# A change to a kernel

A Trainium2 kernel in raw Bass. Each change is traced through the code before it is run; then its result is given, and at the end why.

## The inputs

From the reference program:

~~~python
kernel_name = 'mk_adaln_d2_jaxref_r8_752cd1'
~~~

The reference program's inputs, by name, type and shape:

~~~text
L0_attn_x: float32 [4, 256, 256]
L0_attn_Wq: float32 [256, 2048]
L0_attn_Wk: float32 [256, 2048]
L0_attn_Wv: float32 [256, 2048]
L0_attn_Wz: float32 [256, 2048]
L0_attn_Wa: float32 [256, 16]
L0_attn_Wb: float32 [256, 16]
L0_attn_conv_q_w: float32 [2048, 4]
L0_attn_conv_k_w: float32 [2048, 4]
L0_attn_conv_v_w: float32 [2048, 4]
L0_attn_norm_w: float32 [2048]
L0_attn_Wout: float32 [2048, 256]
L0_ffn_lut: float32 [16]
L0_ffn_gate_idx: int32 [688, 256]
L0_ffn_up_idx: int32 [688, 256]
L0_ffn_down_idx: int32 [256, 688]
L0_c: float32 [4, 256]
L0_wmod: float32 [256, 1536]
L1_attn_wq_codes: float32 [256, 2048]
L1_attn_wq_scales: float32 [8, 2048]
L1_attn_bq: float32 [2048]
L1_attn_wk_codes: float32 [256, 2048]
L1_attn_wk_scales: float32 [8, 2048]
L1_attn_bk: float32 [2048]
L1_attn_wv_codes: float32 [256, 2048]
L1_attn_wv_scales: float32 [8, 2048]
L1_attn_bv: float32 [2048]
L1_attn_wo_codes: float32 [2048, 256]
L1_attn_wo_scales: float32 [64, 256]
L1_attn_bo: float32 [256]
L1_ffn_norm_w: float32 [256]
L1_ffn_gate_w: float32 [32, 256]
L1_ffn_w13: float32 [32, 256, 256]
L1_ffn_w2: float32 [32, 128, 256]
L1_ffn_shared_gate_w: float32 [256, 128]
L1_ffn_shared_up_w: float32 [256, 128]
L1_ffn_shared_down_w: float32 [128, 256]
L1_c: float32 [4, 256]
L1_wmod: float32 [256, 1536]
~~~

## The kernel

This version passes the check below. Parts that the changes do not touch are left out, as marked.

~~~python
from contextlib import ExitStack
import concourse.bass as bass
from concourse import mybir
ALU = mybir.AluOpType
ACT = mybir.ActivationFunctionType
AX = mybir.AxisListType
F32 = mybir.dt.float32
F32R = mybir.dt.float32r
I32 = mybir.dt.int32
U32 = mybir.dt.uint32
P = 128
B, S, D = 4, 256, 256
T = B * S
KC = D // P
NT = T // P
HN = NT // 2
H, HD, TAPS = 16, 128, 4
PAD = TAPS - 1
WIDE = P + TAPS
BAND = NT * WIDE
INTER, LUT = 688, 16
MT = -(-INTER // P)
UPC = KC * INTER
LUTC = 2 * UPC + MT * D
LW = LUTC // H
LPRE, LPOST = 2 * LW, 6 * LW
LC = 336
LCH = -(-LUTC // LC)
# ... lines 29 to 42 left out
assert sorted(LATE_NTH) == list(range(WRING + AHEAD, E))
assert LW * H == LUTC and HD == P
C_ID, C_ONE, C_INV, C_STRICT, C_MASK, C_SEAM, C_COS, C_SIN, C_IOTA, C_TOK = 0, 128, 256, 384, 512, 640, 643, 899, 1155, 1187
C_SEL = 1195
C_ALL = C_SEL + 4 * NT - 1
M_CW, M_NW, M_WBA, M_BQKV, M_BO, M_RMS, M_GW = 0, 192, 208, 272, 320, 322, 324
M_ALL = 324 + KC * E
REUSED = {"moe_T": "a0_q", "moe_x_hi": "a0_k", "moe_x_lo": "a0_v", "moe_ahead": "a0_w_hi", "moe_w_hi": "a0_ssq", "moe_w_lo": "a0_ssq_s", "moe_up_0": "a0_z", "moe_up_1": "a0_S", "moe_act": "a0_A",
# ... lines 51 to 57 stand in the diff
    ctx = ExitStack()
    slot_rows = nc.dram_tensor("slot_rows", (SLOTS, ROW), F32, kind="Internal").ap()
    out_rows = nc.dram_tensor("out_rows", (T * TOPK, D), F32, kind="Internal").ap()
    sq_rows = nc.dram_tensor("sq_rows", (P, T), F32, kind="Internal").ap()
    bands = nc.dram_tensor("bands", (2, P, BAND), F32, kind="Internal").ap()
    named = {}
    def sg(name):
        name = REUSED.get(name, name)
        if name not in named:
            named[name] = ctx.enter_context(nc.semaphore(name))
        return named[name]
    def norm(tag, step, k=KC - 1):
        order = [t for t in ("n0a", "n0b", "r0", "n1a", "n1b", "n2a", "n2b", "n3a", "n4a", "n3b", "n4b")
                 if t not in {"mean": "r0 n4a n4b", "centred": "r0 n4a n4b", "scaled": "r0 n4a n4b", "out": "r0 n4a n4b", "sq": "r0",
                              "var": "r0", "std": "n0a n0b r0 n1a n1b n2a n2b"}.get(step, "").split()]
        if step in ("centred", "sq", "scaled", "out"):
            return sg("norm_" + step), order.index(tag) * KC + k + 1
        return sg("norm_" + step), order.index(tag) + 1
    def at(name, n):
        return sg(name), n + (H if name in REUSED else 0)
# ... lines 78 to 87 left out
        return sg(f"moe_w{LATE_NTH[e] % WRING}"), 16 * (LATE_NTH[e] // WRING + 2)
    def rows_back(j, n):
        return loaded_last(f"moe_xb{2 * j + n}" if j < TOPK - 1 else f"moe_w{n}")
    def scattered(e):
# ... lines 92 to 109 stand in the diff
        strict = cst[:, C_STRICT:C_STRICT + P]
        half_scale, seam = 0.5 * SCALE, cst[:, C_SEAM:C_SEAM + PAD]
        cos_t, sin_t = cst[:, C_COS:C_COS + S], cst[:, C_SIN:C_SIN + S]
        iota_e, tok_id = cst[:, C_IOTA:C_IOTA + E], cst[:, C_TOK:C_TOK + NT]
        small = sb("small", 680)
        used = [0]
        def few(n):
            v = small[:, used[0]:used[0] + n]
            used[0] += n
            assert used[0] <= 640
            return v
        mod = [few(6 * KC * B), few(6 * KC * B)]
        msgn, mabs = few(6 * KC * B), few(6 * KC * B)
        stat, rstd, neg_half = few(NT), few(NT), few(2 * NT)
        ct = [few(KC * B), few(KC * B)]
# ... lines 125 to 127 left out
        lags = few(NT * TAPS)
        ga_bo = few(KC * B)
        eps5, eps6 = few(1), few(1)
        nmax, rsum, rinv = few(8), few(8), few(8)
        lut, lut_step = few(LUT), few(PAIRS)
# ... lines 133 to 143 stand in the diff
        UW = B * (S + PAD)
        (uq, uk, uv, cq, ck, cv0, cv1, qr, kr, sqq, sqk, ze, A,
         gm0, gm1, v_tok, zo, gates, swq, swk, wh0, wh1, wz) = carve(
            UW, UW, UW, T, T, T, T, T + TAPS, T, T, T, T, BAND,
            BAND, BAND, T, T + T // 2, H * NT * TAPS, T, T, QKV, QKV, 2 * KC * P)
# ... lines 149 to 153 left out
        at_w = 3 * UW + 13 * T + T // 2 + TAPS + 3 * BAND + H * NT * TAPS
        wl0, wl1, wz_lo, w_hi0, w_hi1, wz_hi = carve(QKV, QKV, 2 * KC * P, QKV, QKV, 2 * KC * P, base=at_w, of=arena_r)
        w_lo, w_hi = [wl0, wl1], [w_hi0, w_hi1]
        wmod = [G[:, 0:KC * 6 * D], G[:, 4 * T:4 * T + KC * 6 * D]]
        ba_sb = G[0:2 * H, 6 * T:7 * T + PAD]
        n0_c, n0_sq, n0_d = [kr, sqk], [sqq, ze], [v_tok, A]
        ln_c, ln_sq, ln_b = carve(KC * T, KC * T, T)
        lv0, lv1, lb0, lb1 = carve((PAIRS - 1) * LC, (PAIRS - 1) * LC, LC, LC)
        lut_v, lut_b0 = [lv0, lv1], [lb0.bitcast(I32), lb1.bitcast(I32)]
        lut_bits = gm0[:, 0:3 * LC]
# ... lines 164 to 169 stand in the diff
        (qh0, qh1, ql0, ql1, k_h, k_l, vh0, vh1, vl0, vl1) = carve(*[T] * 10, of=arena_r)
        p0, p1 = carve(512, 512, base=10 * T)
        pt_h, pt_l = carve(4 * 512, 4 * 512, base=11 * T, of=arena_r)
        code, scl, w10, w11 = carve(QKV, QKV, QKV, QKV, base=15 * T)
        wqh0, wqh1, wql0, wql1 = carve(QK, QK, QK, QK, base=15 * T + 4 * QKV, of=arena_r)
        (wo_c,) = carve(H * D, base=15 * T + 4 * QKV + 4 * QK)
        wo_s = G[:, 12 * T:12 * T + H * D]
        hh_h, hh_l = lut_w_r[:, 0:KC * T], lut_w_r[:, KC * T:2 * KC * T]
        g_h, g_l = halves[:, 0:KC * T], halves[:, KC * T:2 * KC * T]
# ... lines 179 to 181 left out
        (xr, we0, we1, we2, we3) = carve(KC * T, EW, EW, EW, EW, base=5 * T)
        we = [we0, we1, we2, we3]
        moe_tiles = carve(*[2 * ROW] * RING, *[CAP] * 4, *[2 * D] * RING, T, D, base=10 * T)
# ... lines 185 to 188 left out
        w4, place = carve(NT * TOPK, 2 * E, base=at_x)
        e_halves = carve(*[2 * CAP] * 4, *[2 * D] * 4, base=at_x + NT * TOPK + 2 * E, of=arena_r)
        x_h, x_l, w_h, w_l = e_halves[0:2], e_halves[2:4], e_halves[4:6], e_halves[6:8]
        names = ("eq", "prod", "lg", "ex", "mk", "rank", "val", "far", "m8", "mi", "mif", "slot_f", "slot_i", "mx", "sm", "less", "nth")
        routes = carve(*[TOPK * HN * E, TOPK * HN * E, *[HN * E] * 6, HN * 8, HN * 8, HN * 8, HN * TOPK, HN * TOPK, HN, HN, HN * TOPK * TOPK, HN * TOPK] * 2,
                       E, NT * ROW, EW, base=10 * T)
        *routes, caps, xt, wsh = routes
        route = [dict(zip(names, routes[0:len(names)])), dict(zip(names, routes[len(names):]))]
        def carve_g(o, *sizes):
            v = []
            for n in sizes:
                v.append(G[:, o:o + n])
                o += n
            assert o <= H * T
# ... lines 203 to 209 left out
                return w_ahead[e - WRING]
            return we_of(before(e))
        def before(e):
            return e - 10 if e < 27 else e - 27
# ... lines 214 to 219 stand in the diff
            return v.rearrange("p (i t) -> p i t", t=n)
        def half(t, k, n):
            return t[:, k * T + n * 512:k * T + n * 512 + 512]
        def over_cols(v, n):
# ... lines 224 to 226 left out
        def modv(l, w, k, b):
            c = (w * KC + k) * B + b
# ... lines 229 to 239 left out
        def part(t, k):
            return t[:, k * 512:(k + 1) * 512]
        def part_mean_pe(pe, tag, n, at_bank):
            for k in range(KC):
                i = nc.tensor.matmul(bank(at_bank), inv_d, half(x_t, k, n), start=(k == 0), stop=(k == KC - 1))
# ... lines 245 to 255 left out
        def part_square_act(act, tag, c, sq):
            for k in range(KC):
                act.wait_ge(*norm(tag, "centred", k))
                nc.scalar.activation(part(sq, k), part(c, k), ACT.Square).then_inc(norm(tag, "sq")[0], 1)
        def part_centre_dve(dve, tag, n, c, at_bank=4):
            dve.wait_ge(*norm(tag, "mean"))
            for k in range(KC):
                nc.vector.tensor_tensor(part(c, k), half(x_t, k, n), bank(at_bank), ALU.subtract).then_inc(norm(tag, "centred")[0], 1)
# ... lines 264 to 267 left out
        def part_rstd_pool(pool, tag, n):
            pool.wait_ge(*norm(tag, "stat"))
            nc.gpsimd.tensor_tensor(rstd[:, n * HN:(n + 1) * HN], stat[:, n * HN:(n + 1) * HN], neg_half[:, 0:HN], ALU.pow)\
                .then_inc(norm(tag, "rstd")[0], 1)
# ... lines 272 to 275 left out
        def part_scale_dve(dve, tag, c_, at_bank=4):
            dve.wait_ge(*norm(tag, "spread"))
            for k in range(KC):
                nc.vector.tensor_tensor(part(c_, k), part(c_, k), bank(at_bank), ALU.mult).then_inc(norm(tag, "scaled")[0], 1)
# ... lines 280 to 306 left out
        def half_spread_pe(pe, tag, n):
            pe.wait_ge(*norm(tag, "diag"))
            nc.tensor.matmul(bank(4), ones, half(ln_b, 0, n), start=True, stop=True).then_inc(norm(tag, "spread")[0], 1)
        def half_square_act(act, tag, src, n, ready):
            for k in range(KC):
                act.wait_ge(*norm(*ready, k))
                nc.scalar.activation(half(ln_sq, k, n), half(src, k, n), ACT.Square).then_inc(norm(tag, "sq")[0], 1)
# ... lines 314 to 350 left out
        def ffn_bank(n, m, up):
            return bank((6, 7)[up] if (n, m) == (0, 1) else ((0, 3), (1, 2))[m % 2][up])
# ... lines 353 to 392 left out
        def _(sp):
# ... lines 394 to 416 left out
            def scatter(h, par):
                c = bass.ds(h * NT * TAPS, NT * TAPS)
                sp.dma_start(diagonals(par), by_tile(gates[:, c], TAPS)).then_inc(sg(f"a0_lags{par}"), 16)
# ... lines 420 to 456 left out
            sp.dma_start(lut_idx[:, LPRE:LUTC - LPOST].rearrange("p (h c) -> p h c", c=LW),
                         a["idx"].rearrange("h p c -> p h c")).then_inc(again("in_idx_b")[0], 16)
            sp.dma_start(wout[:, H * D // 2:H * D], a["w_out"][:, H * D // 2:H * D]).then_inc(sg("in_wout_b"), 16)
            sp.dma_start(lut_idx[:, LUTC - LPOST:LUTC], a["idx_post"]).then_inc(again("in_idx_c")[0], 16)
            sp.wait_ge(sg("a0_sq_rows"), 16 * H)
            sp.dma_start(sq_in, sq_rows).then_inc(again("in_sq")[0], 16)
            def load1(h):
                sp.dma_start(code, a["qkv_codes"][h]).then_inc(sg("a1_code"), 16)
# ... lines 465 to 474 stand in the diff
                    .then_inc(sg("in_wo"), 16)
            with sp.Fori(1, H) as h:
                sp.wait_ge(sg("a1_wmul"), h)
                load1(h)
# ... lines 479 to 482 left out
            sp.wait_ge(sg("attn_out"), 4 * KC)
# ... lines 484 to 493 left out
            def load_choice(j, parts=2):
                for wait in scattered(E - TOPK + j):
                    sp.wait_ge(*wait)
                for n in range(parts):
                    c = slice(n * NT // parts, (n + 1) * NT // parts)
# ... lines 499 to 522 left out
            for b in range(B):
                sp.wait_ge(sg("y_out"), KC * (b + 1))
                sp.dma_start(out.rearrange("p (k s) -> p k s", k=KC)[:, :, b * S:b * S + S],
                             x_t.rearrange("p (k s) -> p k s", k=KC)[:, :, b * S:b * S + S]).then_inc(sg("out_written"), 16)
            sp.wait_ge(sg("out_written"), 16 * B)
        @block.tensor
        def _(pe):
# ... lines 530 to 550 left out
            def by_halves(dst, w_h, w_l, x_h, x_l, start, stop):
                nc.tensor.matmul(dst, w_l, x_h, start=start, stop=False, skip_group_check=True)
                nc.tensor.matmul(dst, w_h, x_l, start=False, stop=False, skip_group_check=True)
                return nc.tensor.matmul(dst, w_h, x_h, start=False, stop=stop, skip_group_check=True)
# ... lines 555 to 575 left out
            def project_q(h, par):
# ... lines 577 to 579 left out
                if since(h, 2):
                    pe.wait_ge(sg("a0_v_tok"), h - 1)
# ... lines 582 to 591 left out
            def turn(h, hh, par, st, zq):
# ... lines 593 to 600 left out
                if 2 in st:
                    pe.wait_ge(sg("a0_sq_k"), h)
                    squared_sums(1, "k").then_inc(sg("a0_ssq"), 1)
                if 1 in st:
                    if since(h, 1):
                        pe.wait_ge(sg("a0_silu_z"), h)
                    if since(h, 2):
                        pe.wait_ge(sg("a0_on_lo"), h - 1)
# ... lines 609 to 616 left out
                if 3 in st:
# ... lines 618 to 620 left out
                    t.then_inc(sg("a0_gT"), 1)
# ... lines 622 to 659 left out
                if 1 in st:
                    pe.wait_ge(sg("a0_sq_q"), h + 1)
# ... lines 662 to 666 left out
                if 2 in st:
                    pe.wait_ge(sg("a0_A"), h)
                    pe.wait_ge(sg("a0_v_tok"), h)
                    pe.wait_ge(sg("a0_silu_z"), evens(h))
# ... lines 671 to 674 left out
                    for i in range(1, NT, 2):
                        c = (i - 1) * WIDE + P
                        m = nc.tensor.matmul(slot(1)[0:PAD, i * P:i * P + P], A[:, c:c + PAD], v_at[:, (i - 1) * P:i * P],
# ... lines 678 to 685 left out
            pe.wait_ge(sg("a0_v_tok"), H)
# ... lines 687 to 689 left out
            for m in range(KC):
                project_out(0, m, range(15, 16)).then_inc(sg("attn_out"), 1)
# ... lines 692 to 695 left out
            half_mean_pe(pe, "n1a", 0, 0)
            project_out(1, 0, range(5, 13))
            part_var_pe(pe, "n1a", fsq)
            project_out(1, 0, range(13, 16)).then_inc(sg("attn_out"), 1)
            project_out(1, 1, range(0, 4))
            part_spread_pe(pe, "n1a", fb)
# ... lines 702 to 723 stand in the diff
            pe.wait_ge(sg("lut_done"), -(-2 * UPC // LC))
            gate_up(0, 0)
            gate_up(0, 1)
            half_mean_pe(pe, "n1b", 1, 1)
            gate_up(0, 2)
            gate_up(0, 3)
            part_var_pe(pe, "n1b", fsq)
# ... lines 731 to 733 left out
            pe.wait_ge(*norm("n1b", "stat"))
            modulation(1, 5, range(6))
            part_spread_pe(pe, "n1b", fb)
            pe.wait_ge(sg("lut_done"), LCH)
            down(0)
            pe.wait_ge(*norm("n1b", "out"))
            gate_up(1, 0)
            gate_up(1, 1)
            half_mean_pe(pe, "n2a", 0, 2)
            gate_up(1, 2)
            gate_up(1, 3)
            part_var_pe(pe, "n2a", gsq)
            gate_up(1, 4)
            gate_up(1, 5)
            part_spread_pe(pe, "n2a", gb)
# ... lines 749 to 834 left out
            pe.wait_ge(sg("a1_womul"), 1)
# ... lines 836 to 887 left out
            for n in range(2):
                for m in range(KC):
                    for h in range(H):
# ... lines 891 to 893 left out
                        if h == H - 1:
                            i.then_inc(sg("attn_out"), 1)
# ... lines 896 to 975 left out
        def _(act):
# ... lines 977 to 981 left out
            def copy_ba():
                act.wait_ge(sg("ba_ps"), 1)
                nc.scalar.activation(ba_sb[:, 0:T], psum[0:2 * H, 4 * 512:4 * 512 + T], ACT.Copy).then_inc(sg("ba_sb"), 1)
# ... lines 985 to 987 left out
            def upper0(h, hh, par):
# ... lines 989 to 991 left out
                nc.scalar.activation(w_hi[par], wh[par][:, 0:QKV], ACT.Copy).then_inc(sg("a0_w_hi"), 1)
            def silu_and_tap(h, w, s, dst):
# ... lines 994 to 1006 left out
                nc.scalar.activation(by_batch(dst), by_batch(u[s])[:, :, 0:S], ACT.Copy,
                                     scale=par_in[:, bass.ds(M_CW + (w * H + h) * TAPS, 1)]).then_inc(sg("a0_tap_" + s), 1)
            def lut_act(c):
                o, n = lut_cols(c)
                act.wait_ge(sg("lut_b0"), c + 1)
                if c >= 2:
                    act.wait_ge(sg("lut_done"), c - 1)
                for p in range(1, PAIRS):
                    i = nc.scalar.activation(lut_v[c % 2][:, (p - 1) * LC:(p - 1) * LC + n], lut_b0[c % 2][:, 0:n], ACT.Identity,
                                             bias=lut[:, 2 * p:2 * p + 1], scale=lut_step[:, p:p + 1])
                i.then_inc(sg("lut_v"), 1)
                act.wait_ge(sg("lut_bits"), c + 1)
                nc.scalar.activation(lut_w[:, o:o + n], lut_b0[c % 2][:, 0:n], ACT.Identity, bias=lut[:, 0:1],
                                     scale=lut_step[:, 0:1]).then_inc(sg("lut_v0"), 1)
            def turn(h, hh, par, st, zq):
                if 3 in st:
                    act.wait_ge(sg("a0_o"), h - 1)
                    act.wait_ge(sg("a0_rqk"), h - 1)
                    for i in range(NT):
                        m = nc.scalar.activation(G[:, bass.ds((h - 2) * T + i * P, P)], slot(1)[:, i * P:i * P + P], ACT.Copy,
                                                 scale=rqk[par][:, i:i + 1])
                        if i == NT // 2 - 1:
                            m.then_inc(sg("a0_on_lo"), 1)
                    m.then_inc(sg("a0_on"), 1)
                    act.wait_ge(sg("a0_on"), h - 1)
                    if is_last(h, H + 1):
                        act.wait_ge(sg("a0_sq_rows"), 16 * (H - 1))
                    nc.scalar.activation(v_tok, G[:, bass.ds(h * T - KC * T, T)], ACT.Square).then_inc(sg("a0_sqo"), 1)
                if 4 in st:
                    upper0(h + 1, hh + par, 1 - par)
                if 1 in st:
                    if par == 0:
                        act.wait_ge(sg("a0_wz"), 32 * (hh + 1))
                        nc.scalar.activation(wz_hi, wz, ACT.Copy).then_inc(sg("a0_wz_hi"), 1)
# ... lines 1041 to 1045 left out
                if 3 in st:
                    act.wait_ge(sg("a0_gT"), h - 1)
# ... lines 1048 to 1057 left out
                if 1 in st:
# ... lines 1059 to 1062 left out
                    if since(h, 2):
                        act.wait_ge(sg("a0_gT"), h - 1)
# ... lines 1065 to 1067 left out
                    i.then_inc(sg("a0_silu_z"), 1)
                if is_last(h):
                    lut_act(0)
                if 2 in st:
                    act.wait_ge(sg("a0_vT"), h)
                    if since(h, 2) and not is_last(h):
                        act.wait_ge(sg("a0_sq_rows"), 16 * (h - 1))
                    act.wait_ge(sg("a0_rqk"), h)
                    for i in range(NT):
                        c = slice(i * P, i * P + P)
                        m = nc.scalar.activation((v_last if is_last(h) else v_tok)[:, c], slot(0)[:, c], ACT.Copy,
                                                 scale=rqk[1 - par][:, NT + i:NT + i + 1])
                    m.then_inc(sg("a0_v_tok"), 1)
                if is_last(h):
                    lut_act(1)
# ... lines 1083 to 1087 left out
            for n in range(2):
                for k in range(KC):
                    act.wait_ge(*norm(("n0a", "n0b")[n], "out", k))
                    nc.scalar.activation(half(hh_h, k, n), half(h_t, k, n), ACT.Copy).then_inc(sg("in_hi"), 1)
# ... lines 1092 to 1095 left out
            lut_act(3)
            lut_act(4)
            act.wait_ge(*norm("r0", "spread"))
            nc.scalar.activation(rb, psum[:, 4 * 512:4 * 512 + T], ACT.Copy).then_inc(sg("rms_sb"), 1)
# ... lines 1100 to 1107 stand in the diff
                if s >= 2:
                    act.wait_ge(sg("f_h"), s - 1)
                nc.scalar.activation(sgb[s % 2][0:r, :], ffn_bank(n, m, 0)[0:r, :], ACT.Silu).then_inc(sg("f_silu"), 1)
            def upper_in(n):
                for k in range(KC):
                    act.wait_ge(*norm(("n2a", "n2b")[n], "out", k))
                    nc.scalar.activation(half(g_h, k, n), half(h_t, k, n), ACT.Copy).then_inc(sg("in_hi"), 1)
# ... lines 1115 to 1133 stand in the diff
            upper_in(1)
            def turn1(h, hh, par, st):
                old = 1 - par
                def expo(b):
# ... lines 1138 to 1143 left out
                    for i in range(2):
                        e = nc.scalar.activation(prob[b % 2][:, i * S:i * S + S], bank(4 + b % 2)[:, i * S:i * S + S], ACT.Exp,
# ... lines 1146 to 1148 left out
                def pt_upper(b):
                    act.wait_ge(sg("a1_T"), 4 * (h - 1) + b + 1)
                    nc.scalar.activation(pt_h[:, b * 512:b * 512 + 512], bank(6 + b % 2), ACT.Copy).then_inc(sg("a1_pt_hi"), 1)
# ... lines 1152 to 1172 left out
                if 1 in st:
                    act.wait_ge(sg("a1_v"), h + 1)
                    nc.scalar.activation(v_h[par], slot(0) if since(h, 1) else slot(3), ACT.Copy).then_inc(sg("a1_hi"), 1)
# ... lines 1176 to 1191 left out
            def shared_silu(n):
                act.wait_ge(*at("moe_sh_up", 2 * n + 1))
                nc.scalar.activation(half(sgs, 0, n), bank(n), ACT.Silu).then_inc(sg("moe_sh_silu"), 1)
# ... lines 1195 to 1202 left out
            nc.scalar.activation(wov_t[0:E, :], psum[0:E, 6 * 512:6 * 512 + T], ACT.Copy).then_inc(sg("moe_wov_sb"), 1)
            def rows_e(e):
# ... lines 1205 to 1207 left out
                nc.scalar.activation(x_h[e % 2], bank(e % 2), ACT.Copy).then_inc(sg("moe_x_hi"), 1)
            def weights_e(e):
# ... lines 1210 to 1212 left out
                nc.scalar.activation(w_h[e % 2], we_of(e)[:, 0:2 * D], ACT.Copy).then_inc(sg("moe_w_hi"), 1)
# ... lines 1214 to 1223 left out
            for e in range(E):
# ... lines 1225 to 1229 left out
                if e % 2:
# ... lines 1231 to 1234 left out
                    nc.scalar.activation(eo[e % RING], bank(7), ACT.Copy).then_inc(sg("moe_eo_1"), 1)
# ... lines 1236 to 1239 left out
            for t in range(NT):
                o = t * TOPK * D
                act.wait_ge(*rows_back(0, t // HN))
                nc.scalar.activation(o4[:, o:o + D], o4[:, o:o + D], ACT.Copy, scale=w4[:, t * TOPK:t * TOPK + 1])\
                    .then_inc(sg("moe_scaled"), 1)
        @block.vector
        def _(dve):
            def modulation(l, at_bank, ws, ps, base):
# ... lines 1248 to 1251 left out
                dve.wait_ge(done, base + 1)
# ... lines 1253 to 1260 left out
                dve.wait_ge(done, base + 2)
                if GA in ws:
# ... lines 1263 to 1266 left out
                    dve.wait_ge(done, base + 3)
# ... lines 1268 to 1271 left out
                    dve.wait_ge(done, base + 4)
# ... lines 1273 to 1303 left out
            def gates_by_lag():
# ... lines 1305 to 1308 left out
                nc.vector.tensor_scalar(lags, ones[:, 0:NT * TAPS], half_scale, None, ALU.mult).then_inc(sg("a_sb"), 1)
# ... lines 1310 to 1336 left out
            def lut_dve(c):
# ... lines 1338 to 1340 left out
                if c:
                    dve.wait_ge(sg("lut_done"), c)
# ... lines 1343 to 1357 left out
                i.then_inc(sg("lut_done"), 1)
            def turn(h, hh, par, st, zq):
# ... lines 1360 to 1378 left out
                if 3 in st:
                    dve.wait_ge(sg("a0_on"), h - 1)
                    z = sz[1 - zq][par]
                    nc.vector.tensor_tensor(z, G[:, bass.ds((h - 2) * T, T)], z, ALU.mult).then_inc(sg("a0_g"), 1)
# ... lines 1383 to 1389 left out
                if is_last(h):
                    dve.wait_ge(sg("in_idx"), 32)
                    dve.wait_ge(sg("a0_rs_k"), H)
# ... lines 1393 to 1397 left out
                if 1 in st:
                    if par == 0:
                        dve.wait_ge(sg("a0_wz_hi"), hh + 1)
                        nc.vector.tensor_tensor(wz_lo, wz, wz_hi.bitcast(F32), ALU.subtract).then_inc(sg("a0_wz_lo"), 1)
# ... lines 1402 to 1408 left out
                if 2 in st:
# ... lines 1410 to 1413 left out
                    half = 6 * WIDE
# ... lines 1415 to 1427 left out
            def attn_half(n):
                dve.wait_ge(sg("rms_sb"), 1)
                for k in range(KC):
                    dve.wait_ge(sg("attn_out"), KC * n + k + 1)
                    nc.vector.tensor_tensor(part(fc, k), out_bank(n, k), rb[:, n * 512:n * 512 + 512], ALU.mult).then_inc(sg("y"), 1)
                dve.wait_ge(sg("y"), KC * (n + 1))
                residual_half(dve, n, GA, lambda k: part(fc, k))
                dve.wait_ge(sg("x_new"), KC * (n + 1))
            def ffn_half(n):
                for k in range(KC):
                    dve.wait_ge(sg("f_down"), KC * n + k + 1)
                residual_half(dve, n, GB, lambda k: bank(6 + k))
                dve.wait_ge(sg("x_new"), KC * (n + 3))
            def product_f(n, m):
                r, s = min(P, INTER - m * P), n * MT + m
                dve.wait_ge(sg("f_u"), s + 1)
                dve.wait_ge(sg("f_silu"), s + 1)
                nc.vector.tensor_tensor(hsb[0:r, m * 512:m * 512 + 512], ffn_bank(n, m, 1)[0:r, :], sgb[s % 2][0:r, :], ALU.mult)\
                    .then_inc(sg("f_h"), 1)
            def lower_in(n):
                for k in range(KC):
# ... lines 1449 to 1454 stand in the diff
            dve.wait_ge(sg("rms_sum"), 1)
            nc.vector.tensor_scalar(stat, stat, 1.0 / (H * HD), 1e-6, ALU.mult, ALU.add).then_inc(norm("r0", "stat")[0], 1)
            lut_dve(3)
# ... lines 1458 to 1462 left out
            part_centre_dve(dve, "n1a", 0, fc)
            lut_dve(6)
            part_stat_dve(dve, "n1a", 0)
            lut_dve(7)
            part_diag_dve(dve, "n1a", 0, fb)
# ... lines 1468 to 1498 stand in the diff
            part_centre_dve(dve, "n2b", 1, gc)
            part_stat_dve(dve, "n2b", 1)
            part_diag_dve(dve, "n2b", 1, gb)
            part_modulate_dve(dve, "n2b", 1, 1, gc, SA, CA)
            lower_in(1)
            def turn1(h, hh, par, st):
                old = 1 - par
                def peak(b):
# ... lines 1507 to 1509 left out
                    nc.vector.tensor_reduce(m, by_tile(bank(4 + b % 2), S), AX.X, ALU.max).then_inc(sg("a1_max"), 1)
                    dve.wait_ge(sg("a1_max"), n + 1)
                    nc.vector.tensor_scalar(m, m, -SCALE, None, ALU.mult).then_inc(sg("a1_nmax"), 1)
                def normed(b):
# ... lines 1514 to 1517 left out
                    for i in range(2):
                        p = prob[b % 2][:, i * S:i * S + S]
                        m = nc.vector.tensor_scalar(p, p, rinv[:, 2 * b + i:2 * b + i + 1], None, ALU.mult)
                    m.then_inc(sg("a1_norm"), 1)
                def lower(n, dst, src, upper, bias=None):
                    dve.wait_ge(sg("a1_hi"), 3 * h + n)
                    if bias is None:
# ... lines 1525 to 1584 left out
            def normed_half(n):
                for k in range(KC):
                    dve.wait_ge(sg("attn_out"), 2 * KC + KC * n + k + 1)
# ... lines 1588 to 1594 left out
            def scaled_half(n):
                dve.wait_ge(*at("moe_xt_ps", 2 * n + 2))
                half_diag_dve(dve, ("n4a", "n4b")[n], n, scale4)
                for k in range(KC):
                    nc.vector.tensor_tensor(half(xr, k, n), half(xr, k, n), bank(4), ALU.mult).then_inc(sg("xrn"), 1)
            def chosen_half(n):
# ... lines 1601 to 1629 left out
                nc.vector.tensor_tensor(by_tile(xt.bitcast(I32), ROW)[:, n * HN:(n + 1) * HN, D:ROW], by_tile(r["rank"], E),
                                        over_cols(tok4[:, n * HN:(n + 1) * HN], E), ALU.add).then_inc(sg("moe_dst"), 1)
                dve.wait_ge(*at("moe_dst", n + 1))
# ... lines 1633 to 1660 left out
            def shared_half(n):
                dve.wait_ge(*at("moe_sh_up", 2 * n + 2))
                dve.wait_ge(*at("moe_sh_silu", n + 1))
                nc.vector.tensor_tensor(half(aas, 0, n), bank(2 + n), half(sgs, 0, n), ALU.mult).then_inc(sg("moe_sh_act"), 1)
            def added_half(n):
                for k in range(KC):
                    dve.wait_ge(*at("moe_sh_down", 2 * n + k + 1))
                    nc.vector.tensor_tensor(half(y0, k, n), bank(2 * k + n), half(h_t, k, n), ALU.add).then_inc(sg("moe_y0"), 1)
# ... lines 1669 to 1682 left out
            def rows_e(e):
# ... lines 1684 to 1686 left out
                nc.vector.tensor_tensor(x_l[e % 2], bank(e % 2), x_h[e % 2].bitcast(F32), ALU.subtract).then_inc(sg("moe_x_lo"), 1)
# ... lines 1688 to 1728 left out
            def choice_added(j, t):
                rows = o4[:, t * TOPK * D:(t + 1) * TOPK * D]
                dve.wait_ge(*rows_back(j, t // HN))
                if j == 1:
                    dve.wait_ge(*at("moe_scaled", t + 1))
# ... lines 1734 to 1753 left out
        def _(pool):
# ... lines 1755 to 1758 left out
            nc.gpsimd.memset(ba_sb[:, T:T + PAD], 0.0).then_inc(sg("ba_sb"), 1)
# ... lines 1760 to 1762 left out
            nc.gpsimd.memset(qr[:, T:T + TAPS], 0.0).then_inc(sg("pool_set"), 1)
# ... lines 1764 to 1767 left out
            def turn(h, hh, par, st):
                if 3 in st:
                    pool.wait_ge(sg("a0_sqo"), h - 1)
                    if since(h, 3):
                        pool.wait_ge(sg("a0_sq_rows"), 16 * (h - 2))
                    nc.gpsimd.dma_start(sq_rows, v_tok, accum_op=ALU.add).then_inc(sg("a0_sq_rows"), 16)
# ... lines 1774 to 1778 left out
                if 1 in st:
                    for s in "qk":
                        pool.wait_ge(sg("a0_rc_" + s), h + 1)
                        pool.wait_ge(sg("a0_rs_" + s), h + 1)
                        for to, of in ((0, 64), (64, 0)):
                            nc.gpsimd.dma_start(rot[s][to:to + 64, :], sw[s][of:of + 64, :], accum_op=ALU.add)\
# ... lines 1785 to 1788 left out
            part_rstd_pool(pool, "n1a", 0)
            def weights(h, par):
                pool.wait_ge(sg("a1_code"), 80 * (h + 1))
                if since(h, 2):
                    pool.wait_ge(sg("a1_v"), h - 1)
                nc.gpsimd.tensor_tensor(w1[par], code, scl, ALU.mult).then_inc(sg("a1_wmul"), 1)
            def weights_lower(h, par):
# ... lines 1796 to 1810 stand in the diff
                    weights_lower(2 * i + par, par)
            pool.wait_ge(*at("moe_fill", 2 * 16 * H))
            for t in range(NT):
                n, r = t // HN, route[t // HN]
                pool.wait_ge(*at("moe_dst", n + 1))
# ... lines 1816 to 1897 left out
~~~

## The check

Each version is built for the chip and then run in the instruction-level simulator with its race detector on. The run must end, and the outputs must be finite and agree with the reference within bounds. A version can fail by a data race, a semaphore race, a deadlock, NaN or inf, wrong values, a read of memory that it has not written, or a refusal by the build. The simulator fills memory that was never written with NaN and refuses most reads of bytes that still belong to an earlier tile.

## Change 1, to the kernel above

~~~diff
--- before.py
+++ after.py
@@ -51,7 +51,8 @@
           "moe_silu": "a0_o", "moe_eo_0": "a0_g", "moe_eo_1": "a0_gT", "moe_down": "a0_vT", "moe_xt": "a0_v_tok",
           "moe_sh_up": "a0_rc_k", "moe_mask": "a0_rc_q", "moe_count": "a0_rqk", "moe_sum": "a0_tap_k", "moe_xt_ps": "a0_gT_sb",
           "moe_sh_down": "a0_sqo", "moe_y0": "a0_silu_q", "moe_wov": "a0_silu_k", "moe_slot": "a0_silu_v",
-          "moe_dst": "a0_silu_z", "moe_scaled": "a0_sq_q"}
+          "moe_dst": "a0_silu_z", "f_w_hi": "a0_tap_q", "f_w_lo": "a0_rs_q", "f_x_hi": "a0_rs_k", "f_x_lo": "a0_on_lo",
+          "f_h_hi": "a0_sq_k", "moe_scaled": "a0_sq_q"}
 AGAIN = {"in_idx_b": ("in_x", 32), "in_idx_c": ("in_c", 48), "in_wout_a": ("in_wmod0", 32), "in_wmod1": ("in_wout_b", 32),
          "in_sq": ("in_wmod0b", 32)}
 def build(nc, a, out, b_rows, code_rows):
@@ -92,18 +93,18 @@
         return [(sg(f"moe_sc{r}"), 32 * ((e - r) // RING + 1)) for r in range(RING)]
     def sb(name, cols, dt=F32):
         return ctx.enter_context(nc.sbuf_tensor(name, [P, cols], dt))[:, :]
-    def twice(name, cols):
+    def twice(name, first, cols):
         with nc.sbuf_tensor(name, [P, cols], F32) as t:
             plain = t[:, :]
-        return plain, sb(name + "_r", cols, F32R)
+        return plain, sb(name + "_r", first, F32R), sb(name + "_s", cols - first, F32R)
     with ctx:
         psum = ctx.enter_context(nc.psum_tensor("psum", [P, 8 * 512], F32))[:, :]
         def bank(i, n=512):
             return psum[:, i * 512:i * 512 + n]
         x_t, h_t = sb("x_t", KC * T), sb("h_t", KC * T)
         cst, par_in = sb("cst", C_ALL), sb("par_in", M_ALL)
-        G, halves = twice("G", H * T + LUTC)
-        lut_w, lut_w_r = G[:, H * T:H * T + LUTC], halves[:, H * T:H * T + LUTC]
+        G, halves, lut_w_r = twice("G", H * T, H * T + LUTC)
+        lut_w = G[:, H * T:H * T + LUTC]
         nowhere, nil = sb("nowhere", ROW), sb("nil", D)
         lut_idx = lut_w.bitcast(I32)
         ident, ones, inv_d = cst[:, C_ID:C_ID + P], cst[:, C_ONE:C_ONE + P], cst[:, C_INV:C_INV + P]
@@ -133,11 +134,16 @@
         tok4 = few(NT)
         std, scale4, gate_rms = few(NT), few(NT), few(KC * E)
         ARENA = 24832
-        arena, arena_r = twice("arena", ARENA)
+        UPPER = 3 * (B * (S + PAD)) + 9 * T + TAPS + 3 * BAND
+        arena, *arena_r = twice("arena", UPPER, ARENA)
         def carve(*sizes, base=0, of=arena):
             o, v = base, []
             for n in sizes:
-                v.append(of[:, o:o + n])
+                if of is not arena:
+                    assert o + n <= UPPER or o >= UPPER
+                    v.append(arena_r[0][:, o:o + n] if o < UPPER else arena_r[1][:, o - UPPER:o - UPPER + n])
+                else:
+                    v.append(of[:, o:o + n])
                 o += n
             assert o <= ARENA, o
             return v
@@ -164,6 +170,13 @@
         (hsb,) = carve(MT * 512, base=3 * UW + 3 * T)
         v_last, sgb, fc, fsq, fb = sqq, [sqq[:, 0:512], sqq[:, 512:1024]], sqk, ze, A[:, 0:T]
         rb, sq_in = swq, swk
+        (wg_h,) = carve(2 * UPC, base=UPPER, of=arena_r)
+        wd_h, wd_l = halves[:, 10 * T + 512:12 * T], lut_w_r[:, 2 * UPC:LUTC]
+        xf = [[halves[:, 0:T], halves[:, T:2 * T]], [halves[:, 2 * T:3 * T], halves[:, 3 * T:4 * T]]]
+        hsb_h = carve(*[512] * MT, base=at_w, of=arena_r)
+        (hsb_l,) = carve(MT * 512, base=3 * UW + 3 * T, of=arena_r)
+        in_full = (0, 1)
+        split_order = [m for m in range(MT) if m not in in_full] + list(in_full)
         (wout,) = carve(H * D, base=at_w)
         gc, gsq, gb = G[:, 8 * T:9 * T], G[:, 9 * T:10 * T], G[:, 10 * T:10 * T + 512]
         QK = 2 * KC * P
@@ -214,6 +227,13 @@
         (diag3,) = carve_g(EW, T)
         def chunk(t, k):
             return t[:, k * T:(k + 1) * T]
+        def f_w_hi_at(m):
+            return split_order.index(m) + 1 + (2 if m in in_full else 0)
+        def up_tile(t, m):
+            r = min(P, INTER - m * P)
+            return t[:, 0:2 * UPC].rearrange("p (j c) -> p j c", c=INTER)[:, :, m * P:m * P + r]
+        def down_part(t, j):
+            return t[:, j * MT * P:(j + 1) * MT * P]
         def by_batch(v):
             return v.rearrange("p (b s) -> p b s", b=B)
         def by_tile(v, n=P):
@@ -465,10 +485,11 @@
                 for g in range(4):
                     sp.dma_start(scl[32 * g:32 * g + 32, :], a["qkv_scales"][h][g:g + 1, :].broadcast_to([32, QKV]))\
                         .then_inc(sg("a1_code"), 16)
-            sp.wait_ge(sg("a0_gT"), H)
-            load1(0)
             sp.wait_ge(sg("attn_out"), 2 * KC)
             sp.dma_start(wmod[1], a["wmod1"]).then_inc(again("in_wmod1")[0], 16)
+            sp.wait_ge(sg("f_u"), 2 * MT)
+            load1(0)
+            sp.wait_ge(sg("f_down"), 2 * KC)
             sp.dma_start(wo_c, a["wo_codes"]).then_inc(sg("in_wo"), 16)
             for g in range(4):
                 sp.dma_start(wo_s[32 * g:32 * g + 32, :], a["wo_scales"][g:g + 1, :].broadcast_to([32, H * D]))\
@@ -702,22 +723,33 @@
             project_out(1, 1, range(4, 16)).then_inc(sg("attn_out"), 1)
             def gate_up(n, m):
                 r, s = min(P, INTER - m * P), n * MT + m
-                if s >= 2:
+                full = n == 0 and m in in_full
+                if s >= 2 and s != 3:
                     pe.wait_ge(sg("f_h"), s - 1)
+                if not full:
+                    pe.wait_ge(*at("f_x_lo", KC * (n + 1)))
+                    pe.wait_ge(*at("f_w_lo", f_w_hi_at(m)))
                 for up in range(2):
                     if s == 3:
                         pe.wait_ge(sg("y"), KC + up + 1)
                     for k in range(KC):
-                        i = nc.tensor.matmul(ffn_bank(n, m, up)[0:r, :], lut_w[:, up * UPC + k * INTER + m * P:up * UPC + k * INTER + m * P + r],
-                                             half(h_t, k, n), start=(k == 0), stop=(k == KC - 1))
+                        w = slice(up * UPC + k * INTER + m * P, up * UPC + k * INTER + m * P + r)
+                        if full:
+                            i = nc.tensor.matmul(ffn_bank(n, m, up)[0:r, :], lut_w[:, w], half(h_t, k, n),
+                                                 start=(k == 0), stop=(k == KC - 1))
+                        else:
+                            i = by_halves(ffn_bank(n, m, up)[0:r, :], wg_h[:, w], lut_w_r[:, w], part(xf[n][0], k), part(xf[n][1], k),
+                                          k == 0, k == KC - 1)
                     i.then_inc(sg(("f_g", "f_u")[up]), 1)
             def down(n):
+                pe.wait_ge(*at("f_w_lo", MT - len(in_full) + 2))
                 for m in range(MT):
                     r = min(P, INTER - m * P)
-                    pe.wait_ge(sg("f_h"), n * MT + m + 1)
+                    pe.wait_ge(*at("f_h_lo", n * MT + m + 1))
                     for o in range(KC):
-                        i = nc.tensor.matmul(bank(6 + o), lut_w[0:r, 2 * UPC + m * D + o * P:2 * UPC + m * D + o * P + P],
-                                             hsb[0:r, m * 512:m * 512 + 512], start=(m == 0), stop=(m == MT - 1))
+                        c = slice(m * D + o * P, m * D + o * P + P)
+                        i = by_halves(bank(6 + o), wd_h[0:r, c], wd_l[0:r, c], hsb_h[m][0:r, :], hsb_l[0:r, m * 512:m * 512 + 512],
+                                      m == 0, m == MT - 1)
                         if m == MT - 1:
                             i.then_inc(sg("f_down"), 1)
             pe.wait_ge(*norm("n1a", "out"))
@@ -1100,8 +1132,28 @@
             lut_act(5)
             lut_act(6)
             part_square_act(act, "n1a", fc, fsq)
-            for c in range(7, 11):
-                lut_act(c)
+            lut_act(7)
+            lut_act(8)
+            lut_act(9)
+            def upper_x(n):
+                for k in range(KC):
+                    act.wait_ge(*norm(("n1a", "n1b")[n], "out", k))
+                    nc.scalar.activation(part(xf[n][0], k), half(h_t, k, n), ACT.Copy).then_inc(sg("f_x_hi"), 1)
+            def upper_gate_up(m):
+                act.wait_ge(sg("lut_done"), -(-2 * UPC // LC))
+                act.wait_ge(sg("a0_sq_rows"), 16 * H)
+                nc.scalar.activation(up_tile(wg_h, m), up_tile(lut_w, m), ACT.Copy).then_inc(sg("f_w_hi"), 1)
+            def upper_down():
+                act.wait_ge(sg("lut_done"), LCH)
+                act.wait_ge(sg("attn_out"), 2 * KC)
+                for j in range(2):
+                    nc.scalar.activation(down_part(wd_h, j), down_part(lut_w[:, 2 * UPC:LUTC], j), ACT.Copy).then_inc(sg("f_w_hi"), 1)
+            def upper_h(n, m):
+                r = min(P, INTER - m * P)
+                act.wait_ge(sg("f_h"), n * MT + m + 1)
+                nc.scalar.activation(hsb_h[m][0:r, :], hsb[0:r, m * 512:m * 512 + 512], ACT.Copy).then_inc(sg("f_h_hi"), 1)
+            upper_x(0)
+            lut_act(10)
             def silu_f(n, m):
                 r, s = min(P, INTER - m * P), n * MT + m
                 act.wait_ge(sg("f_g"), s + 1)
@@ -1115,19 +1167,39 @@
             def upper_w1(h, par):
                 act.wait_ge(sg("a1_wmul"), h + 1)
                 nc.scalar.activation(w1_h[par], w1[par][:, 0:QK], ACT.Copy).then_inc(sg("a1_w_hi"), 1)
+            upper_gate_up(2)
+            upper_gate_up(3)
             silu_f(0, 0)
             lut_act(11)
+            upper_gate_up(4)
             silu_f(0, 1)
+            upper_h(0, 0)
+            upper_gate_up(5)
+            silu_f(0, 2)
+            upper_h(0, 1)
             lut_act(12)
-            silu_f(0, 2)
             part_square_act(act, "n1b", fc, fsq)
-            for m in range(3, MT):
-                silu_f(0, m)
-            for m in range(0, 3):
-                silu_f(1, m)
+            silu_f(0, 3)
+            upper_h(0, 2)
+            silu_f(0, 4)
+            upper_h(0, 3)
+            upper_down()
+            silu_f(0, 5)
+            upper_h(0, 4)
+            upper_h(0, 5)
+            upper_gate_up(0)
+            upper_gate_up(1)
+            upper_x(1)
+            silu_f(1, 0)
+            silu_f(1, 1)
+            upper_h(1, 0)
+            silu_f(1, 2)
+            upper_h(1, 1)
             part_square_act(act, "n2a", gc, gsq)
             for m in range(3, MT):
                 silu_f(1, m)
+                upper_h(1, m - 1)
+            upper_h(1, MT - 1)
             upper_w1(0, 0)
             upper_in(0)
             part_square_act(act, "n2b", gc, gsq)
@@ -1449,6 +1521,27 @@
                     dve.wait_ge(sg("in_hi"), KC * (n + 2) + k + 1)
                     nc.vector.tensor_tensor(half(g_l, k, n), half(h_t, k, n), half(g_h, k, n).bitcast(F32), ALU.subtract)\
                         .then_inc(sg("in_lo"), 1)
+            def lower_x(n):
+                for k in range(KC):
+                    dve.wait_ge(*at("f_x_hi", KC * n + k + 1))
+                    nc.vector.tensor_tensor(part(xf[n][1], k), half(h_t, k, n), part(xf[n][0], k).bitcast(F32), ALU.subtract)\
+                        .then_inc(sg("f_x_lo"), 1)
+            def lower_gate_up(m):
+                dve.wait_ge(*at("f_w_hi", f_w_hi_at(m)))
+                if m in in_full:
+                    dve.wait_ge(sg("f_u"), m + 1)
+                nc.vector.tensor_tensor(up_tile(lut_w_r, m), up_tile(lut_w, m), up_tile(wg_h, m).bitcast(F32), ALU.subtract)\
+                    .then_inc(sg("f_w_lo"), 1)
+            def lower_down():
+                for j in range(2):
+                    dve.wait_ge(*at("f_w_hi", MT - len(in_full) + j + 1))
+                    nc.vector.tensor_tensor(down_part(wd_l, j), down_part(lut_w[:, 2 * UPC:LUTC], j), down_part(wd_h, j).bitcast(F32),
+                                            ALU.subtract).then_inc(sg("f_w_lo"), 1)
+            def lower_h(n, m):
+                r, c = min(P, INTER - m * P), slice(m * 512, m * 512 + 512)
+                dve.wait_ge(*at("f_h_hi", n * MT + m + 1))
+                nc.vector.tensor_tensor(hsb_l[0:r, c], hsb[0:r, c], hsb_h[m][0:r, :].bitcast(F32), ALU.subtract)\
+                    .then_inc(sg("f_h_lo"), 1)
             lut_dve(2)
             dve.wait_ge(*again("in_sq"))
             nc.vector.tensor_reduce(stat, by_tile(sq_in), AX.X, ALU.add).then_inc(sg("rms_sum"), 1)
@@ -1468,31 +1561,52 @@
             lut_dve(8)
             part_modulate_dve(dve, "n1a", 0, 0, fc, SB_, CB)
             lut_dve(9)
+            lower_x(0)
             lut_dve(10)
+            lower_gate_up(2)
             attn_half(1)
+            lower_gate_up(3)
             product_f(0, 0)
             lut_dve(11)
             product_f(0, 1)
+            lower_h(0, 0)
+            lower_gate_up(4)
             part_centre_dve(dve, "n1b", 1, fc)
+            product_f(0, 2)
+            lower_gate_up(5)
+            lower_h(0, 1)
             lut_dve(12)
-            product_f(0, 2)
             product_f(0, 3)
+            lower_h(0, 2)
             part_stat_dve(dve, "n1b", 1)
             product_f(0, 4)
             part_diag_dve(dve, "n1b", 1, fb)
+            lower_h(0, 3)
+            lower_down()
             product_f(0, 5)
+            lower_h(0, 4)
+            lower_h(0, 5)
             part_modulate_dve(dve, "n1b", 1, 0, fc, SB_, CB)
+            lower_gate_up(0)
+            lower_x(1)
+            lower_gate_up(1)
             modulation(1, 5, range(6), 3, 6)
             ffn_half(0)
             product_f(1, 0)
             product_f(1, 1)
+            lower_h(1, 0)
             part_centre_dve(dve, "n2a", 0, gc)
             product_f(1, 2)
+            lower_h(1, 1)
             product_f(1, 3)
+            lower_h(1, 2)
             part_stat_dve(dve, "n2a", 0)
             product_f(1, 4)
             part_diag_dve(dve, "n2a", 0, gb)
+            lower_h(1, 3)
             product_f(1, 5)
+            lower_h(1, 4)
+            lower_h(1, 5)
             part_modulate_dve(dve, "n2a", 0, 1, gc, SA, CA)
             lower_in(0)
             ffn_half(1)
@@ -1796,15 +1910,15 @@
                 pool.wait_ge(sg("a1_w_hi"), h + 1)
                 nc.gpsimd.tensor_tensor(w1_l[par], w1[par][:, 0:QK], w1_h[par].bitcast(F32), ALU.subtract)\
                     .then_inc(sg("a1_w_lo"), 1)
+            part_rstd_pool(pool, "n1b", 1)
+            part_rstd_pool(pool, "n2a", 0)
             weights(0, 0)
-            part_rstd_pool(pool, "n1b", 1)
-            pool.wait_ge(sg("in_wo"), 80)
-            nc.gpsimd.tensor_tensor(wo_c, wo_c, wo_s, ALU.mult).then_inc(sg("a1_womul"), 1)
-            part_rstd_pool(pool, "n2a", 0)
             weights_lower(0, 0)
             part_rstd_pool(pool, "n2b", 1)
             weights(1, 1)
             weights_lower(1, 1)
+            pool.wait_ge(sg("in_wo"), 80)
+            nc.gpsimd.tensor_tensor(wo_c, wo_c, wo_s, ALU.mult).then_inc(sg("a1_womul"), 1)
             with pool.Fori(1, H // 2) as i:
                 for par in range(2):
                     weights(2 * i + par, par)
~~~

### Trace

1. Hunks in order.
- REUSED gains f_w_hi, f_w_lo, f_x_hi, f_x_lo and f_h_hi on a0_tap_q, a0_rs_q, a0_rs_k, a0_on_lo and a0_sq_k. f_h_lo is a new semaphore.
- `twice` makes two F32R tensors. G splits at H*T, the arena at UPPER. `carve` picks one.
- New views: wg_h, wd_h, wd_l, xf, hsb_h, hsb_l, plus helper functions.
- SP: load1(0) waits f_u 12, wo_c/wo_s wait f_down 4.
- PE: gate_up and down use split operands.
- ACT and DVE: upper_* and lower_* are interleaved. Pool: the order of weights and womul changes.

2. Layout. UW=1036, BAND=1056, so UPPER = 3108+9216+4+3168 = 15496, which is v_tok's start. at_w = 20616. Does a printed arena_r carve straddle 15496? qh0.. run 10240..20480 in pieces of 1024: piece 5 would be 15360..16384, which straddles.

3. Correction of that count: `carve(*[T] * 10, of=arena_r)` has no base, so it covers 0..10240. pt_h and pt_l cover 11264..15360; wqh starts at 18432; w_hi starts above at_w; hsb_l is 6180..9252. None straddles. e_halves depends on at_x, whose line is left out. The total of each pair is unchanged; 15496*4 = 61984 bytes is a multiple of 32, and H*T*4 is too, so the second tensor can follow the first directly.

4. Are the xf bytes free? xf is halves 0..4096, heads 0 to 3. upper_x(0) waits n1a "out", behind n1a spread. PE issues `project_out(1, 1, range(0, 4))` before `part_spread_pe(pe, "n1a", fb)`. The Trainium skill's TensorE page states that matmuls complete in program order, so the last printed reads of heads 0..3 precede the spread increment. wmod[1] is 4096..7168, disjoint.

5. wd_h is halves 10752..12288, 1536 columns = MT*D. It overlaps heads 10 and 11; `act.wait_ge(sg("attn_out"), 2 * KC)` covers those reads. gb ends at 10752 and wo_s starts at 12288.

6. wg_h is 15496..18248, over v_tok, zo and part of gates. v_tok's last DMA reader is covered by the a0_sq_rows 16*H wait; attention output, and hence n1a, follows the use of zo and gates. rb at 18568 is clear. load1(0) writes from 15360 on after f_u 12, when every gate_up has completed. DVE's reads of wg_h precede the f_w_lo values that those gate_ups require.

7. hsb_h is 20616..23688 over wout. upper_h(0,0) waits f_h 1; DVE product_f(0,0) follows attn_half(1), which waits attn_out 4. wo_c (20480..24576) waits f_down 4, after down(1). For n=1, hsb and hsb_h are rewritten only after ffn_half(0) waits f_down 2, so down(0) has finished reading.

8. Semaphore numbers. split_order = [2,3,4,5,0,1]; f_w_hi_at gives 1,2,3,4 for m=2..5, then 7 and 8 for m=0 and 1. ACT issues 2,3,4,5, two down parts (5,6), 0, 1; DVE the same. down waits 4+2=6. All have base 16 by `at`. The old names carry one count per head as their increments and waits show: a0_on_lo is incremented in turn part 3, a0_rs_k is waited for `>= H`. a0_on_lo passes from ACT to DVE, but DVE increments only behind f_x_hi, later than ACT's last. The old waits feed the attention result and are finished. The increments of tap_q and rs_q are partly left out.

9. In-place low halves. lower_gate_up(0) overwrites columns that the full F32 matmul reads; `dve.wait_ge(sg("f_u"), m + 1)` closes it. Tiles 2..5 have no full reader: gate_up(0,2) onward takes wg_h and lut_w_r. Columns below 2752 are complete at lut_done 9; later chunks start at 3024. lower_h waits f_h_hi, so ACT has read hsb.

10. PSUM. The f_h wait is dropped at s=3. Banks there are 1,2; s=1 used 6,7, so f_h 2 protects nothing, and the y waits 3 and 4 cover the attention output. s=4 (0,3) waits f_h 3, s=6 waits 5, s=7 waits 6. down(1)'s f_h_lo 7 comes after ffn_half(0) read banks 6,7. by_halves sets start once per bank group. For m=5, M=48: only rows 0..47 are read, so quadrant rounding does not matter.

11. Cycles, first half. ACT lut_act(9), upper_x(0), lut_act(10), tiles 2 and 3, silu(0,0). DVE modulates n1a, lut 9, lower_x(0), lut 10, tile 2, attn_half(1), tile 3, product 0. Each need is met by an earlier item. Next lh(0,0) needs upper_h after silu(0,1), met; product 2 needs PE gate_up(0,2) with f_x_lo 18 and f_w_lo 17, met; lh(0,1) needs f_h 2; lut 12 precedes ACT's square of n1b; product 3 needs f_w_lo 18. gate_up(0,4) and (0,5) need 19 and 20, both issued earlier. lower_down needs lut_done 13, given by lut_dve(12). Products 4, 5 and lh(0,4), lh(0,5) follow.

12. Second half. Tiles 0 and 1 follow upper_h(0,5), and upper_x(1) follows them and n1b out. DVE: tile 0, lower_x(1), tile 1, modulation, ffn_half(0). PE gate_up(1,0) needs f_w_lo 23 and f_x_lo 20. silu(1,1) needs f_h 6, then upper_h(1,0) needs f_h 7. In the tail silu(1,5), upper_h(1,4), upper_h(1,5) match DVE's order. Pool does n1b and n2a rstd before weights(0,0), so the later load1 cannot hold those norms. upper_w1(0,0) needs a1_wmul 1, hence load1 after f_u 12, met.

13. upper_in(0) and lower_in(0) write g_h and g_l, over xf. Could lower_in(0) hit xf[1] while read? DVE product_f(1,5) waits f_u 12 first, so no.

14. Pool's womul now follows weights_lower(1,1), which waits a1_w_hi 2 from ACT's second upper_w1. PE waits `a1_womul` at a block-level line. If that stood ahead of layer 1's turns, and ACT's upper step needed PE, there would be a cycle. Both placements are left out; multiplied output weights serve the projection printed after them, which suggests a late wait. SP itself issues in_wo before its head loop, so in_wo 80 is reachable.

15. Operands. ACT.Copy and DVE subtract write F32R in SBUF, all at partition 0. The up_tile views are 3-D with step INTER, within dim-0 rules. Each F32R matmul operand is written under an F32R name: wg_h, lut_w_r, xf, wd_h, hsb_h, hsb_l.

16. Weighing: no fault is found in the printed lines. The riskiest new access is xf over heads 0..3, closed by the n1a spread issued after `project_out(1, 1, range(0, 4))`. Remaining risk lies in the moved womul and in the unseen at_x carve. The forecast is a pass.

Verdict before the run: it passes the check (chance of passing: 77 in 100).

### Result

The version passed the check. It also gave the right result on a Trainium2 chip.

## Why change 1 passed

A near version read memory that it had not written, or went out of bounds:

~~~text
RuntimeError: Attempt to read data for sbuf tensor G_r (id: 11) accessed memory that's potentially conflicting with
  - G (line 97, 
~~~

From that version to this one (the hunks that bear on the fault; 4 others are left out):

~~~diff
--- before.py
+++ after.py
@@ -94,8 +94,8 @@
     def sb(name, cols, dt=F32):
         return ctx.enter_context(nc.sbuf_tensor(name, [P, cols], dt))[:, :]
-    def twice(name, cols):
+    def twice(name, first, cols):
         with nc.sbuf_tensor(name, [P, cols], F32) as t:
             plain = t[:, :]
-        return plain, sb(name + "_r", cols, F32R)
+        return plain, sb(name + "_r", first, F32R), sb(name + "_s", cols - first, F32R)
     with ctx:
         psum = ctx.enter_context(nc.psum_tensor("psum", [P, 8 * 512], F32))[:, :]
@@ -104,6 +104,6 @@
         x_t, h_t = sb("x_t", KC * T), sb("h_t", KC * T)
         cst, par_in = sb("cst", C_ALL), sb("par_in", M_ALL)
-        G, halves = twice("G", H * T + LUTC)
-        lut_w, lut_w_r = G[:, H * T:H * T + LUTC], halves[:, H * T:H * T + LUTC]
+        G, halves, lut_w_r = twice("G", H * T, H * T + LUTC)
+        lut_w = G[:, H * T:H * T + LUTC]
         nowhere, nil = sb("nowhere", ROW), sb("nil", D)
         lut_idx = lut_w.bitcast(I32)
@@ -1527,15 +1531,15 @@
                 if m in in_full:
                     dve.wait_ge(sg("f_u"), m + 1)
-                nc.vector.tensor_tensor(up_tile(lut_w_r, m), up_tile(lut_w_r, m).bitcast(F32), up_tile(wg_h, m).bitcast(F32), ALU.subtract)\
+                nc.vector.tensor_tensor(up_tile(lut_w_r, m), up_tile(lut_w, m), up_tile(wg_h, m).bitcast(F32), ALU.subtract)\
                     .then_inc(sg("f_w_lo"), 1)
             def lower_down():
                 for j in range(2):
                     dve.wait_ge(*at("f_w_hi", MT - len(in_full) + j + 1))
-                    nc.vector.tensor_tensor(down_part(wd_l, j), down_part(wd_l, j).bitcast(F32), down_part(wd_h, j).bitcast(F32),
+                    nc.vector.tensor_tensor(down_part(wd_l, j), down_part(lut_w[:, 2 * UPC:LUTC], j), down_part(wd_h, j).bitcast(F32),
                                             ALU.subtract).then_inc(sg("f_w_lo"), 1)
             def lower_h(n, m):
                 r, c = min(P, INTER - m * P), slice(m * 512, m * 512 + 512)
                 dve.wait_ge(*at("f_h_hi", n * MT + m + 1))
-                nc.vector.tensor_tensor(hsb_l[0:r, c], hsb_l[0:r, c].bitcast(F32), hsb_h[m][0:r, :].bitcast(F32), ALU.subtract)\
+                nc.vector.tensor_tensor(hsb_l[0:r, c], hsb[0:r, c], hsb_h[m][0:r, :].bitcast(F32), ALU.subtract)\
                     .then_inc(sg("f_h_lo"), 1)
             lut_dve(2)
~~~

This holds because each new low half is read under the name that last wrote its bytes. `lut_act` fills `lut_w`, an F32 view of `G`. `lower_gate_up` then reads `up_tile(lut_w, m)` and writes `up_tile(lut_w_r, m)` over the same bytes. `lower_down` reads `lut_w[:, 2 * UPC:LUTC]`, and `lower_h` reads `hsb[0:r, c]`. PE reads the F32R names afterwards, behind `f_w_lo` and `f_h_lo`.

The near version read `up_tile(lut_w_r, m).bitcast(F32)`. There `lut_w_r` was a slice of `G_r`, whose bytes `G` had written. The message reports exactly that pair: a read of `G_r` conflicting with `G`. It names no instruction, so `lower_gate_up(2)`, the first such read in DVE order, is the likely one. The bitcast changes the dtype but not the tensor.

The deciding rule is the checker's, taken from the task text and the message: most reads through one tensor of bytes that belong to another are refused. The data in those bytes was the same under either name, so the chip would likely have read the right values (not run).

The near version also kept `G_r` in one piece. Whether its split in `twice` was needed as well is not shown: not run separately.

The trace in hindsight. The forecast was right, though no step checked the fact that the near version turns on. Step 15 came nearest: it lists F32R operands as written under F32R names (`wd_l` only through `lut_w_r`, of which it is a slice), but never asks under which name DVE reads its first input.

Step 2 is false: "piece 5 would be 15360..16384, which straddles". The carve has no base and covers 0..10240, as step 3 corrects.

Step 8's "All have base 16" holds for the five new names in `REUSED`, but not for `f_h_lo`, which is not in `REUSED`: there `at` adds 0, as step 10's 7 assumes.

Steps 3 (`at_x`), 8 (tap and rotation increments) and 14 (place of the `a1_womul` wait) rested on left-out lines. The pass settles their doubts for the simulator, and the chip run gave the right result.

To carry over. When F32 and F32R tensors share bytes and a split is done in place, check for every read, both inputs of the subtraction included, that it uses the tensor name that last wrote those bytes; a bitcast does not change the name.
